# A change to a kernel

A Trainium2 kernel in raw Bass. Each change is traced through the code before it is run; then its result is given, and at the end why.

## The inputs

The reference program's inputs, by name, type and shape:

~~~text
x: float32 [4, 512, 128]
ctx_1024: float32 [4, 77, 128]
condB_tau: float32 [4]
fside_BxS2_0: float32 [4, 77]
condB_pt: float32 [4]
_lenS2: int32 [4]
L0_xcond_Wq: float32 [128, 128]
L0_xcond_bq: float32 [128]
L0_xcond_Wk: float32 [128, 128]
L0_xcond_bk: float32 [128]
L0_xcond_Wv: float32 [128, 128]
L0_xcond_bv: float32 [128]
L0_xcond_Wo: float32 [128, 128]
L0_xcond_bo: float32 [128]
L0_ffn_ln_gamma: float32 [128]
L0_ffn_ln_beta: float32 [128]
L0_ffn_Wr: float32 [8, 128]
L0_ffn_W12: float32 [8, 1024, 128]
L0_ffn_W3: float32 [8, 128, 512]
L1_xcond_Wq: float32 [128, 128]
L1_xcond_bq: float32 [128]
L1_xcond_Wk: float32 [128, 128]
L1_xcond_bk: float32 [128]
L1_xcond_Wv: float32 [128, 128]
L1_xcond_bv: float32 [128]
L1_xcond_Wo: float32 [128, 128]
L1_xcond_bo: float32 [128]
L1_ffn_w1: float32 [512, 128]
L1_ffn_conv_w: float32 [512, 1, 3]
L1_ffn_conv_b: float32 [512]
L1_ffn_w2: float32 [128, 512]
L2_xcond_W_a: float32 [128, 128]
L2_xcond_W_c: float32 [128, 256]
L2_ffn_Wqkv: float32 [6, 128, 3072]
L2_ffn_q_scale: float32 [6, 64]
L2_ffn_k_scale: float32 [6, 64]
L2_ffn_Wo: float32 [6, 1024, 128]
L2_ffn_ln_g: float32 [6, 128]
L2_ffn_ln_b: float32 [6, 128]
L2_ffn_W1: float32 [6, 128, 682]
L2_ffn_b1: float32 [6, 682]
L2_ffn_W2: float32 [6, 341, 128]
L2_ffn_b2: float32 [6, 128]
L3_xcond_Wq: float32 [128, 128]
L3_xcond_bq: float32 [128]
L3_xcond_Wk: float32 [128, 128]
L3_xcond_bk: float32 [128]
L3_xcond_Wv: float32 [128, 128]
L3_xcond_bv: float32 [128]
L3_xcond_Wo: float32 [128, 128]
L3_xcond_bo: float32 [128]
L3_ffn_Wg: float32 [8, 128]
L3_ffn_W1: float32 [8, 128, 512]
L3_ffn_b1: float32 [8, 512]
L3_ffn_W2: float32 [8, 512, 128]
L3_ffn_b2: float32 [8, 128]
~~~

## The kernel

This version passes the check below. Parts that the changes do not touch are left out, as marked.

~~~python
from contextlib import ExitStack
from itertools import chain
import numpy as np
import concourse.bass as bass
from concourse import mybir
F32 = mybir.dt.float32
BF16 = mybir.dt.bfloat16
I32 = mybir.dt.int32
U32 = mybir.dt.uint32
ALU = mybir.AluOpType
ACT = mybir.ActivationFunctionType
AX = mybir.AxisListType
B, S, D, L = 4, 512, 128, 77
NT = B * S // 128
H = 16
E = 8
DEPTH = 6
# ... lines 18 to 39 left out
        self.sem, self.n = sem, 0
# ... lines 41 to 46 left out
        self.K, self.base = K, {}
# ... lines 48 to 52 left out
    def at(self, event, n):
        return self.K.s[event], self.base[event] + n
class Memory:
# ... lines 56 to 59 left out
        self.at = 0
    def words(self, n):
        a = self.at
        self.at += n
        assert self.at <= self.words_in_all, self.at
        return self.mem[:, a:a + n]
    def tile3(self, a, b):
        return view(self.words(a * b), "p (a b) -> p a b", a=a)
    def tile4(self, a, b, c):
        return view(self.words(a * b * c), "p (a b c) -> p a b c", a=a, b=b)
class Kernel:
    def __init__(self, nc, ctx, d, kept, slots, out):
        self.nc, self.d, self.kept, self.slots, self.out = nc, d, kept, slots, out
# ... lines 73 to 76 left out
        words, tile3, tile4 = m.words, m.tile3, m.tile4
        self.X = tile3(NT, D)
        self.XN = tile3(NT, D)
        self.xT = tile3(B, 34 + S)
        self.ident = words(128)
        self.onesf = words(128)
# ... lines 83 to 91 left out
        self.rots = tile4(4, 2, 64)
        self.ctxT = tile3(B, L)
        self.tauB = words(B)
        self.ptB = words(B)
        self.lenI = words(B).bitcast(I32)
        self.lenB = words(B)
        self.idx = words(L)
        self.sel3 = words(3)
        self.st = tile3(NT, 6)
        self.mv = tile3(NT, 2)
        self.va, self.rs, self.rt = words(NT), words(NT), words(NT)
# ... lines 103 to 109 stand in the diff
        self.deltaT = words(B)
        self.dl3 = view(words(2 * 4 * L).bitcast(BF16), "p (a b c) -> p a b c", a=B, b=4)
        self.xweights("0")
        self.xweights("1")
        self.xw["3"] = self.xw["0"]
        self.w1T, self.w2T = words(512), tile3(4, 128)
        self.cvw, self.cvb = tile3(4, 3), words(4)
        self.Wa, self.WcT = words(128), tile3(2, 128)
        self.lng, self.lnb = words(1), words(1)
        self.WrT = words(E)
        self.masks = tile3(2, 64)
# ... lines 121 to 124 left out
        words = self.m.words
# ... lines 126 to 132 left out
        sem = self.s["xw" + n]
# ... lines 134 to 137 left out
    def load_l2(self, e, i):
        w, sem, d = self.l2[i % 2], self.s[f"l2_{i % 2}"], self.d
        e.dma_start(w["Wqkv"], d["Wqkv"][i]).then_inc(sem, 16)
        e.dma_start(w["Wo"], d["L2Wo"][i]).then_inc(sem, 16)
        e.dma_start(w["qs"], d["qks"][i].partition_broadcast(128)).then_inc(sem, 16)
    def l2_loaded(self, l):
        return self.s[f"l2_{l % 2}"], 48 * (l // 2 + 1)
    def load_l2f(self, e, i):
        w, sem, d = self.l2f, self.s["l2f"], self.d
        e.dma_start(w["W1"], d["W1"][i]).then_inc(sem, 16)
        e.dma_start(w["W2"][:, 0:2, :], d["W2"][i, 0:256, :].rearrange("(c p) n -> p c n", p=128)).then_inc(sem, 16)
        e.dma_start(w["W2"][0:85, 2, :], d["W2"][i, 256:341, :]).then_inc(sem, 16)
# ... lines 150 to 156 stand in the diff
        if eps is not None:
            t = v(e.tensor_scalar(a, eps[0], eps[1], None, ALU.add))
            yield
            e.wait_ge(v.sem, t)
        if least is not None:
            t = v(e.tensor_scalar(a, a, least, None, ALU.max))
            yield
            e.wait_ge(v.sem, t)
        t = v(e.tensor_scalar(yi, ai, 1, None, ALU.arith_shift_right))
        yield
        e.wait_ge(v.sem, t)
        t = v(e.tensor_scalar(yi, yi, -1.0, float(0x5F3759DF), ALU.mult, ALU.add))
# ... lines 169 to 219 left out
    for sem, value in ends:
        e.wait_ge(sem, value)
class Prologue:
    def __init__(self, K):
        self.K = K
# ... lines 225 to 227 left out
        K, d, first = self.K, self.K.d, self.K.s["first"]
# ... lines 229 to 263 left out
    def gpsimd(self, e):
        K = self.K
        e.memset(K.onesf, 1.0).then_inc(K.s["first_cleared"], 1)
# ... lines 267 to 269 left out
        K = self.K
# ... lines 271 to 278 left out
class Delta:
    def __init__(self, K, name):
        self.K, self.name = K, name
        m = K.m
        m.at = K.late
        self.dlf, self.dl1, self.dlt = (m.tile3(B, L) for _ in range(3))
# ... lines 285 to 288 left out
        K, v = self.K, self.K.v
# ... lines 290 to 306 left out
class CrossAttention:
    NW = NT // 2
    NQ = 2 * NW
    TOTALS = dict(keys_mm=1, values_mm=1, keys=1, values=4, query_bias=1, value_frame=2, keys_spread=B, rows=NT, row_bias=B,
                  rows_turned=B, cols=B, queries_mm=B, queries=B, scored=4 * NW, maxed=4 * NW, max_turn=NW, max_cols=NW,
                  lessened=4 * NQ, exped=4 * NQ, weighed=NQ, att=NW, projected=NW, added=NW)
    def __init__(self, K, n, where, before, arrive=None, last=None, delta=None, pt_where=None):
        self.K, self.n, self.before, self.arrive, self.last, self.delta = K, n, before, arrive, last, delta
        self.w = K.xw[n]
        m = K.m
        m.at = where
        words, tile3, tile4 = m.words, m.tile3, m.tile4
        self.kTs = words(B * L)
        self.kz = tile4(B, 4, L)
        self.vz = tile3(B, 512)
        self.oz = tile3(4, 32)
        self.qT = tile3(2, S)
        self.mx = [tile3(2, 128) for _ in range(2)]
# ... lines 325 to 334 left out
        self.s = s = Events(K, self.TOTALS)
        self.ends = [s.at("added", self.NW)] + ([(K.s["constants"], 1)] if last else [])
    def tensor(self, e):
        K, s, w, ps = self.K, self.s, self.w, self.K.ps
        after(e, self.before)
        e.wait_ge(K.s["xw" + self.n], 128)
        e.matmul(ps[:, 7, 0:B * L], w["Wk"], view(K.ctxT, "p b l -> p (b l)"), start=True, stop=True,
                 skip_group_check=True).then_inc(s("keys_mm"), 1)
        for b in range(B):
            o = ps[0:L, 6, 128 * b:128 * b + 128]
            e.matmul(o, K.ctxT[:, b, :], w["Wv"], start=True, stop=False, skip_group_check=True)
            last = e.matmul(o, K.onesf[0:1, 0:L], w["bv"][0:1], start=False, stop=True, skip_group_check=True)
# ... lines 347 to 374 left out
        K, s = self.K, self.s
# ... lines 376 to 379 left out
    def pe_queries(self, e, b):
        K, s = self.K, self.s
        e.wait_ge(*s.at("cols", b + 1))
        e.matmul(K.ps[:, 7, :], self.w["Wq"], K.chunk(b), start=True, stop=True,
                 skip_group_check=True).then_inc(s("queries_mm"), 1)
    def pe_score(self, e, w, k):
        K, s, b = self.K, self.s, w // 2
# ... lines 387 to 395 left out
        for x in range(2):
            j = 2 * (k % 2) + x
            p = slice(32 * j, 32 * j + 3)
            e.matmul(K.ps[:, first + x, 0:4 * L], K.ones3[p, 0:128], view(K.dl3[p, b], "p h l -> p (h l)"), start=True,
                     stop=False, skip_group_check=True)
        for x in range(2):
            j = 2 * (k % 2) + x
            p = slice(32 * j, 32 * j + 32)
            last = e.matmul(K.ps[:, first + x, 0:4 * L], self.qT[p, b % 2, 128 * t:128 * t + 128],
                            view(self.kz[p, b], "p h l -> p (h l)"), start=False, stop=True, skip_group_check=True)
        last.then_inc(s("scored"), 1)
    def pe_turn_max(self, e, w):
        K, s = self.K, self.s
# ... lines 409 to 416 left out
    def pe_less(self, e, q):
        K, s, (w, rd) = self.K, self.s, divmod(q, 2)
# ... lines 419 to 421 left out
        for x in range(2):
            i = 2 * rd + x
            for j in range(4):
# ... lines 425 to 427 left out
                e.matmul(K.ps[0:L, 2 + j, 256 * x:256 * x + 256], self.kz[p, b, i, :], self.qT[p, b % 2, cols], start=True,
                         stop=False, skip_group_check=True)
            for j in range(4):
                p = slice(32 * j, 32 * j + 32)
                last = e.matmul(K.ps[0:L, 2 + j, 256 * x:256 * x + 256], K.pick[p, i, :], self.mT[w % 2][p, :], start=False,
                                stop=True, skip_group_check=True)
                if x == 1:
                    last.then_inc(s("lessened"), 1)
    def pe_weigh(self, e, q):
        K, s, (w, rd) = self.K, self.s, divmod(q, 2)
# ... lines 438 to 444 left out
        for x in range(2):
            i = 2 * rd + x
            for j in range(4):
                h = 32 * (4 * j + i)
                e.matmul(K.ps[32 * j:32 * j + 32, 6, 0:256], self.vz[0:L, b, h:h + 32], pt[0:L, j, x, :], start=i == 0,
                         stop=i == 3, skip_group_check=True)
            for j in range(4):
                last = e.matmul(K.ps[32 * j:32 * j + 32, 6, 256:512], self.oz[0:L, i, :], pt[0:L, j, x, :], start=False,
                                stop=i == 3, skip_group_check=True)
        last.then_inc(s("weighed"), 1)
    def pe_project(self, e, w):
        K, s = self.K, self.s
# ... lines 457 to 463 left out
        for t in range(2):
            last = e.matmul(K.ps[:, 7, 128 * t:128 * t + 128], self.oT[:, 128 * t:128 * t + 128], self.w["Wo"], start=True,
                            stop=True, skip_group_check=True)
        last.then_inc(s("projected"), 1)
    def vector(self, e):
        K, s, v = self.K, self.s, self.K.v
# ... lines 470 to 528 left out
        K, ready = self.K, None
# ... lines 530 to 533 left out
    def v_max(self, e, w, k):
# ... lines 535 to 537 left out
        e.wait_ge(*s.at("scored", 4 * w + k + 1))
# ... lines 539 to 554 left out
        K, s, ps = self.K, self.s, self.K.ps
# ... lines 556 to 586 left out
        K, s = self.K, self.s
# ... lines 588 to 590 left out
        K, s = self.K, self.s
# ... lines 592 to 599 left out
        K, s = self.K, self.s
# ... lines 601 to 615 left out
def moe0_weights(K):
    K.m.at = K.base
    return K.m.tile3(E, 1024), K.m.tile4(E, 4, 128)
def moe3_weights(K):
    K.m.at = K.base
    return K.m.tile3(E, 512), K.m.tile4(E, 4, 128), K.m.tile3(E, 4), K.m.tile3(E, 128)
class Experts:
    TOTALS = dict(rows=NT, rows_turned=B, cols=B, routed=1, lessened=1, exped=1, one_hot=2, counted=1, placed=1, fetchable=1,
# ... lines 624 to 626 left out
    def __init__(self, K, tag, cap, k_major, before):
        self.K, self.tag, self.cap, self.k_major, self.before = K, tag, cap, k_major, before
        self.place_memory()
        words, tile3, tile4 = K.m.words, K.m.tile3, K.m.tile4
        self.lg, self.probs = tile3(NT, E), tile3(NT, E)
        self.extra_memory()
        self.smax, self.ssum = words(NT), words(NT)
        self.m8, self.ix, self.ixf = tile3(NT, 8), tile3(NT, 8), tile3(2, NT)
        self.oh, self.sa, self.sc, self.pre = (tile4(2, NT, E) for _ in range(4))
        self.rank, self.fits, self.wt, self.pos = (tile3(2, NT) for _ in range(4))
        self.put, self.get = (tile3(2, NT) for _ in range(2))
        self.xe = tile4(E, 5, 128)
        self.gathered = view(self.xe, "p e t d -> p (e t d)")[:, 0:2 * NT * 128].rearrange("p (k t d) -> p k t d", k=2,
                                                                                        t=NT)
        self.past_gathered = K.m.at
        self.xTe = [words(SLOTS) for _ in range(2)]
        self.hT = [tile3(4, SLOTS) for _ in range(2)]
        self.ye = [tile3(5, 128) for _ in range(2)]
        self.halves = [slice(0, (cap + 1) // 2), slice((cap + 1) // 2, cap)]
        self.s = Events(K, self.TOTALS)
# ... lines 647 to 649 left out
    def vector(self, e):
        K, s = self.K, self.s
# ... lines 652 to 658 left out
        K.v(e.tensor_scalar(self.lg, view(K.ps[:, 2, 0:NT * E], "p (t e) -> p t e", e=E), lo, hi, ALU.max, ALU.min))
# ... lines 660 to 677 left out
    def v_places(self, e):
        K, s, v, ps = self.K, self.s, self.K.v, self.K.ps
# ... lines 680 to 683 left out
        n = 2 * NT * E
        e.wait_ge(v.sem, v.n)
        for i in range(NT):
            t = v(e.max(m8[:, i, :], self.probs[:, i, :]))
        e.wait_ge(v.sem, t)
        for i in range(NT):
# ... lines 690 to 694 left out
        for k in range(2):
            e.tensor_tensor(oh[:, k], bc(K.iota8, 1, NT), bc(ixf[:, k, :], 2, E), ALU.is_equal).then_inc(s("one_hot"), 1)
# ... lines 697 to 700 left out
        for d in (1, 2, 4, 8):
            e.wait_ge(v.sem, v.n)
            v(e.tensor_tensor(dst[:, :, d:, :], src[:, :, d:, :], src[:, :, :NT - d, :], ALU.add))
# ... lines 704 to 711 left out
        if self.k_major:
            v(e.tensor_tensor(r1, r1, bc(a[:, 0, NT - 1, :], 1, NT), ALU.add))
# ... lines 714 to 736 left out
    def tensor(self, e):
        K, s, ps = self.K, self.s, self.K.ps
# ... lines 739 to 746 left out
        for i in range(NT):
            last = e.matmul(ps[:, 2, E * i:E * i + E], K.tokens(i), self.router, start=True, stop=True,
                            skip_group_check=True)
        last.then_inc(s("routed"), 1)
        n = 2 * NT * E
# ... lines 752 to 754 left out
        e.matmul(ps[:, 0, 0:n], K.lower, oh, start=True, stop=True, skip_group_check=True)
        e.matmul(ps[:, 1, 0:n], K.onesf, oh, start=True, stop=True, skip_group_check=True).then_inc(s("counted"), 1)
# ... lines 757 to 770 left out
        K, s, ps = self.K, self.s, self.K.ps
# ... lines 772 to 784 left out
    def pe_down(self, e, x):
# ... lines 786 to 791 left out
        for j in range(5):
            m = min(128, self.cap - 128 * j)
            o = self.K.ps[0:m, 6 + j // 4, 128 * (j % 4):128 * (j % 4) + 128]
            for c in range(4):
                last = e.matmul(o, self.hT[r][:, c, 128 * j:128 * j + m], self.down[:, x, c, :], start=c == 0, stop=c == 3,
                                skip_group_check=True)
# ... lines 798 to 806 left out
    def gpsimd(self, e):
        K, s = self.K, self.s
# ... lines 809 to 813 left out
        for i in range(NT):
# ... lines 815 to 830 left out
        K, s = self.K, self.s
# ... lines 832 to 841 left out
        K, v = self.K, self.K.v
# ... lines 843 to 849 left out
class SwigluExperts(Experts):
    TOTALS = dict(Experts.TOTALS, first_norm=NT, silu=8 * E)
# ... lines 852 to 862 left out
    def v_norm(self, e):
        K = self.K
        K.layernorm(e, K.X, K.XN, self.s("first_norm"))
        K.layernorm(e, K.XN, K.XN, self.s("rows"), ready=self.s.at("first_norm", NT))
# ... lines 867 to 869 left out
        K, s = self.K, self.s
# ... lines 871 to 874 left out
    def pe_up(self, e, x, c):
        s, ps = self.s, self.K.ps
        for h, z in enumerate(self.halves):
# ... lines 878 to 882 left out
            e.matmul(ps[:, k, 0:n], self.W12[:, x, 128 * c:128 * c + 128], cols, start=True, stop=True,
                     skip_group_check=True)
            e.matmul(ps[:, k + 1, 0:n], self.W12[:, x, 512 + 128 * c:640 + 128 * c], cols, start=True, stop=True,
                     skip_group_check=True).then_inc(s("up"), 1)
    def v_experts(self, e):
        s, ps = self.s, self.K.ps
        for x in range(E):
            for c in range(4):
                for h, z in enumerate(self.halves):
# ... lines 892 to 896 left out
                    e.tensor_tensor(self.hT[x % 2][:, c, z], ps[:, 2 * r + 1, 0:n], self.sg[r][:, 0:n],
# ... lines 898 to 909 left out
        K, s, ps = self.K, self.s, self.K.ps
# ... lines 911 to 937 left out
class GeluExperts(Experts):
# ... lines 939 to 945 left out
    def place_memory(self):
        K = self.K
        self.W1, self.down, self.b1, self.b2 = moe3_weights(K)
        K.m.at = max(K.m.at, K.base + 12288)
# ... lines 950 to 956 left out
        K, s = self.K, self.s
        e.wait_ge(*s.at("rows_turned", b + 1))
        e.activation(K.chunk(b), K.ps[:, 6 + b % 2, :], ACT.Copy).then_inc(s("cols"), 1)
    def pe_up(self, e, x, c):
        s = self.s
        for h, z in enumerate(self.halves):
# ... lines 963 to 965 left out
            e.matmul(self.K.ps[:, cell % 6, 0:z.stop - z.start], self.W1[:, x, 128 * c:128 * c + 128],
                     self.xTe[x % 2][:, z], start=True, stop=True, skip_group_check=True).then_inc(s("up"), 1)
    def a_experts(self, e):
        s = self.s
        e.wait_ge(*self.weights_loaded)
        for x in range(E):
            if x >= 2:
                e.wait_ge(*s.at("down", x - 1))
            for c in range(4):
                for h, z in enumerate(self.halves):
                    cell = 8 * x + 2 * c + h
                    e.wait_ge(*s.at("up", cell + 1))
                    e.activation(self.hT[x % 2][:, c, z], self.K.ps[:, cell % 6, 0:z.stop - z.start], ACT.Gelu,
                                 bias=self.b1[:, x, c:c + 1]).then_inc(s("hidden"), 1)
# ... lines 980 to 995 left out
    def v_out(self, e, x):
# ... lines 997 to 1002 left out
        e.tensor_tensor(self.ye[r][:, 0:4, :], view(ps[:, 6, :], "p (t d) -> p t d", t=4), bc(self.b2[:, x, :], 1, 4),
                        ALU.add).then_inc(s("y"), 1)
        e.tensor_tensor(self.ye[r][0:m, 4, :], ps[0:m, 7, 0:128], self.b2[0:m, x, :], ALU.add).then_inc(s("y"), 1)
class ConvMlp:
    TOTALS = dict(weight_sums=2, weight_totals=1, first_weights=1, second_weights=1, padded=2, normed=NT, rows=NT,
                  rows_turned=B, cols=B, up=NT, hidden_cols=NT, convolved=NT, activated=NT, back=NT, hidden_rows=NT,
                  rounded=NT, rounded_turn=NT, cols2=NT, down=NT, added=NT)
    def __init__(self, K, before):
        self.K, self.before = K, before
        m = K.m
        m.at = K.base
        words, tile3, tile4 = m.words, m.tile3, m.tile4
# ... lines 1015 to 1019 left out
        self.amax, self.sc1, self.inv, self.inv2 = (words(NT) for _ in range(4))
# ... lines 1021 to 1024 left out
        self.s = Events(K, self.TOTALS)
        self.ends = [self.s.at("added", NT)]
    def vector(self, e):
        K, s = self.K, self.s
# ... lines 1029 to 1044 left out
        K, s, v, ws, wm, wr, wt = self.K, self.s, self.K.v, self.ws, self.wm, self.wr, self.wt
# ... lines 1046 to 1076 left out
        K, s, v, XN = self.K, self.s, self.K.v, self.K.XN
# ... lines 1078 to 1093 left out
        K, s, v, b, c = self.K, self.s, self.K.v, n // 4, n % 4
# ... lines 1095 to 1120 left out
    def tensor(self, e):
        K, s, ps = self.K, self.s, self.K.ps
        after(e, self.before)
        e.wait_ge(*s.at("weight_sums", 2))
        e.matmul(ps[:, 0, 0:2], K.onesf, self.ws, start=True, stop=True,
                 skip_group_check=True).then_inc(s("weight_totals"), 1)
# ... lines 1127 to 1143 left out
    def pe_up(self, e, n):
# ... lines 1145 to 1149 left out
        e.matmul(self.K.ps[:, k, :], self.wq1[:, 128 * c:128 * c + 128], self.K.chunk(b), start=True, stop=True,
                 skip_group_check=True).then_inc(s("up"), 1)
# ... lines 1152 to 1173 left out
    def pe_down(self, e, i):
# ... lines 1175 to 1180 left out
        for c in range(4):
            last = e.matmul(self.K.ps[:, k, 0:128], self.q2T[:, r, c, :], self.wq2[:, c, :], start=c == 0, stop=c == 3,
                            skip_group_check=True)
        last.then_inc(s("down"), 1)
    def scalar(self, e):
        K, s, ps = self.K, self.s, self.K.ps
# ... lines 1187 to 1215 left out
        K, s = self.K, self.s
# ... lines 1217 to 1224 left out
class WindowAttention:
    TOTALS = dict(offset=1, bell=1, rows=NT, rows_turned=B, cols=B, queries_mm=B, queries=B, scored=B, lessened=B, exped=B,
                  weights=B, turned=B, weight_cols=B, weighed=B, context=B, gate=B, gated=B, added=B)
    def __init__(self, K, before):
        self.K, self.before = K, before
        m = K.m
        m.at = K.base
        words, tile3 = m.words, m.tile3
        self.st, self.en = words(B), words(B)
        self.m1, self.keep, self.neg, self.gs = (tile3(B, L) for _ in range(4))
        self.zT = tile3(B, S)
        self.sb = [tile3(4, L) for _ in range(2)]
        self.mx = words(NT)
        self.sm = words(NT)
# ... lines 1239 to 1241 left out
        self.s = Events(K, self.TOTALS)
        self.ends = [self.s.at("added", B)]
    def vector(self, e):
        K, s = self.K, self.s
# ... lines 1246 to 1258 left out
        K, s, v = self.K, self.s, self.K.v
# ... lines 1260 to 1273 left out
    def v_attend(self, e, b):
        K, s, v, k = self.K, self.s, self.K.v, b % 2
# ... lines 1276 to 1278 left out
        e.wait_ge(*s.at("scored", b + 1))
# ... lines 1280 to 1301 left out
    def tensor(self, e):
        K, s, ps = self.K, self.s, self.K.ps
# ... lines 1304 to 1309 left out
        for b in range(B):
# ... lines 1311 to 1313 left out
            e.matmul(ps[:, 6 + b % 2, :], K.Wa, K.chunk(b), start=True, stop=True,
                     skip_group_check=True).then_inc(s("queries_mm"), 1)
        for b in range(B + 4):
            if b < B:
# ... lines 1318 to 1321 left out
                for j in range(4):
                    last = e.matmul(p[:, j, :], self.zT[:, b, 128 * j:128 * j + 128], K.ctxT[:, b, :], start=True, stop=True,
                                    skip_group_check=True)
                last.then_inc(s("scored"), 1)
# ... lines 1326 to 1333 left out
            if 0 <= b - 2 < B:
# ... lines 1335 to 1338 left out
                e.matmul(ps[:, k, :], K.ctxk[0:L, x, :], self.pT[x % 2][0:L], start=True, stop=True,
                         skip_group_check=True).then_inc(s("weighed"), 1)
            if 0 <= b - 3 < B:
                self.pe_gate(e, b - 3)
    def pe_gate(self, e, b):
        K, s, r = self.K, self.s, b % 2
# ... lines 1345 to 1349 left out
        for j in range(4):
            o = K.ps[:, 6 + r, 128 * j:128 * j + 128]
            e.matmul(o, self.cT[r][:, 128 * j:128 * j + 128], K.WcT[:, 0, :], start=True, stop=False, skip_group_check=True)
            last = e.matmul(o, K.tokens(4 * b + j), K.WcT[:, 1, :], start=False, stop=True, skip_group_check=True)
        last.then_inc(s("gate"), 1)
    def scalar(self, e):
        K, s, a, ps = self.K, self.s, self.K.a, self.K.ps
# ... lines 1357 to 1384 left out
                x = b - 3
                e.wait_ge(*s.at("gate", x + 1))
                if x >= 2:
                    e.wait_ge(*s.at("added", x - 1))
                e.activation(self.th[x % 2], ps[:, 6 + x % 2, :], ACT.Tanh).then_inc(s("gated"), 1)
    def gpsimd(self, e):
        pass
    def sync(self, e):
        pass
class LocalTransformer:
    NU = 8 * DEPTH
# ... lines 1396 to 1402 stand in the diff
                  p_cols=NG, p_cols_too=NG, values_mm=4 * NU, values=4 * NU, values_shifted=16 * (2 * NU - NF),
                  weighed=2 * NG, out_cols=2 * NG, projected=NU, attention_added=NU, shift_mm=NF, mlp_shifted=NF,
                  mlp_kept=NF, mlp_rows=8 * NF, mlp_turned=2 * NF, mlp_cols=2 * NF, mlp_up=12 * NF, mlp_biased=12 * NF,
                  gelu=6 * NF, mlp_hidden=6 * NF, mlp_down=2 * NF, mlp_added=2 * NF, back=16, summed=1)
    def __init__(self, K, before):
        self.K, self.before = K, before
        m = K.m
        m.at = K.base5
        words, tile3, tile4 = m.words, m.tile3, m.tile4
        queries = words(2 * 2048)
        self.qT = [view(queries[:, 2048 * r:2048 * r + 2048], "p (b c q) -> p b c q", b=2, c=8) for r in range(2)]
        self.kT = [tile4(2, 8, 160) for _ in range(2)]
        self.VN = [tile3(2, 1024) for _ in range(2)]
        self.VS = tile3(2, 1024)
# ... lines 1417 to 1425 left out
        self.hT = tile3(3, 512), view(queries[:, 0:1536], "p (c n) -> p c n", c=3)
        self.gl = [[xn[:, 0:512], xn[:, 512:1024], words(512)],
                   [queries[:, 1536 + 512 * c:2048 + 512 * c] for c in range(3)]]
        self.s = Events(K, self.TOTALS)
# ... lines 1430 to 1440 left out
    def beside(self, hl, w, when):
        f = hl - 1
        if hl + 1 < self.NF:
            if (w, when) in ((5, 0), (6, 0)):
                yield "turn_x", hl + 1, w - 5
            if (w, when) == (4, 2) and hl % 2 == 1:
                yield "tables", (hl + 1) // 2, 0
        if f >= 0:
            yield from {(0, 2): [("shift", f, 0)], (1, 0): [("stats", f, 0)], (1, 4): [("guess", f, 0)], (1, 3): [("norm", f, 0)],
                        (2, 1): [("turn", f, 0), ("turn", f, 1)], (2, 2): [("up", f, 0)], (3, 1): [("up", f, 1)],
                        (3, 2): [("up", f, 2)], (4, 0): [("gate", f, 0)], (4, 1): [("down", f, 0), ("up", f, 3)],
                        (4, 2): [("up", f, 4)], (5, 0): [("up", f, 5), ("gate", f, 1)],
                        (5, 1): [("down", f, 1)]}.get((w, when), [])
# ... lines 1454 to 1461 stand in the diff
            for i in range(4):
                self.pe_rotate(e, r, i)
        for n in range(4):
            self.pe_values(e, 0, n)
        for r in range(2):
            for i in range(4):
                self.pe_by_feature(e, r, i)
        for i in range(4):
            self.pe_rotate(e, 2, i)
        for g in range(self.NG + 1):
            u, half = divmod(g, 2)
            hl, w = divmod(g, 8)
            this, last, turned, placed = g < self.NG, g >= 1, g + 3 < self.NG, g + 2 < self.NG
# ... lines 1475 to 1500 left out
        f = self.NF - 1
# ... lines 1502 to 1520 left out
    def pe_turn_x(self, e, hl, bb, k):
        s, b = self.s, 2 * (hl % 2) + bb
        if hl < 2:
            e.wait_ge(*s.at("x_normed", 8 * (b // 2) + 8))
        else:
            e.wait_ge(*s.at("mlp_added", 2 * (hl - 2) + bb + 1))
        after(e, self.freed[k])
        self.K.turn_rows(e, self.K.X, b, k).then_inc(s("x_turned"), 1)
        self.freed[k] = [s.at("x_cols", 2 * (2 * hl + bb) + 2)]
    def pe_rotate(self, e, r, i):
# ... lines 1531 to 1533 left out
        if i == 0 and t4 == 0:
            e.wait_ge(*s.at("x_cols", 2 * (2 * hl + bb) + 2))
            e.wait_ge(*self.K.l2_loaded(l))
        after(e, self.freed[o])
        e.matmul(self.K.ps[:, o, :], self.columns(u, bb), self.K.l2[l % 2]["Wqkv"][:, 512 * i:512 * i + 512], start=True,
                 stop=True, skip_group_check=True).then_inc(s("qk"), 1)
        self.freed[o] = [s.at("rotated_half", 4 * r + i + 1)]
    def pe_values(self, e, u, n):
# ... lines 1542 to 1544 left out
        after(e, self.freed[k])
        e.matmul(self.K.ps[:, k, :], self.columns(u, bb), self.K.l2[l % 2]["Wqkv"][:, 2048 + 512 * j:2560 + 512 * j],
                 start=True, stop=True, skip_group_check=True).then_inc(s("values_mm"), 1)
        self.freed[k] = [s.at("values", 4 * u + n + 1)]
    def pe_by_feature(self, e, r, i):
# ... lines 1550 to 1553 left out
        after(e, self.freed[o])
# ... lines 1555 to 1558 left out
        self.freed[o] = [s.at("placed", 4 * r + i + 1)]
    def pe_scores(self, e, g):
# ... lines 1561 to 1566 left out
        for odd in range(2):
            after(e, self.freed[3 + odd])
            e.matmul(ps[:, 3 + odd, :], self.K.identb, mask, start=True, stop=False, skip_group_check=True)
        for c2 in range(4):
            for wi, wn in enumerate(self.windows(g)):
                for odd in range(2):
                    for bb in range(2):
                        for hp in range(2):
                            c, row, at = 2 * c2 + odd, 64 * bb + 32 * (hp ^ odd), 128 * c2 + 64 * wi
                            last = e.matmul(ps[row:row + 32, 3 + odd, at:at + 64],
                                            self.qT[ur][64 * hp:64 * hp + 64, bb, c, 32 * wn:32 * wn + 32],
                                            self.kT[ur][64 * hp:64 * hp + 64, bb, c, 32 * wn:32 * wn + 64], start=False,
                                            stop=c2 == 3 and wi == 1, skip_group_check=True)
                    if c2 == 3 and wi == 1:
                        last.then_inc(s("scored"), 1)
        for odd in range(2):
            self.freed[3 + odd] = [s.at("lessened", 2 * g + odd + 1)]
    def pe_turn_p(self, e, g, j):
# ... lines 1585 to 1587 left out
        after(e, self.freed[k])
# ... lines 1589 to 1592 left out
        self.freed[k] = [s.at("p_cols_too" if j else "p_cols", g + 1)]
    def pe_weigh(self, e, g):
# ... lines 1595 to 1602 left out
        after(e, self.freed[7])
        after(e, self.freed[6])
        for bb in range(2):
            for c in range(8):
                for wi in range(2):
                    for hp in range(2):
                        keys, at = slice(64 * wi, 64 * wi + 64), 256 * bb + 32 * c
                        last = e.matmul(ps[64 * hp:64 * hp + 64, 7 - wi, at:at + 32],
                                        src[keys, bb, 128 * c + 64 * hp:128 * c + 64 * hp + 64],
                                        self.PT[keys, c % 2, c // 2, bb, hp ^ c % 2, :], start=True, stop=True, skip_group_check=True)
                    if bb == 1 and c == 7:
                        last.then_inc(s("weighed"), 1)
        self.freed[7] = [s.at("out_cols", 2 * g + 1)]
        self.freed[6] = [s.at("out_cols", 2 * g + 2)]
# ... lines 1617 to 1619 left out
    def pe_project(self, e, u):
# ... lines 1621 to 1623 left out
        after(e, self.freed[3])
        for bb in range(2):
            for c in range(8):
                last = e.matmul(ps[:, 3, 128 * bb:128 * bb + 128], self.oT[:, c, bb, :], self.K.l2[l % 2]["Wo"][:, c, :],
                                start=c == 0, stop=c == 7, skip_group_check=True)
        last.then_inc(s("projected"), 1)
        self.freed[3] = [s.at("attention_added", u + 1)]
    def pe_shift(self, e, f):
# ... lines 1632 to 1637 left out
        after(e, self.freed[7])
        e.matmul(ps[:, 7, :], self.K.shiftm, X[:, c, 64:128], start=True, stop=False, skip_group_check=True)
        e.matmul(o[:, :, 1:4, :], self.K.carrym, xs[:, :, 0:3, :], start=False, stop=True,
                 skip_group_check=True).then_inc(s("shift_mm"), 1)
        self.freed[7] = [s.at("mlp_shifted", f + 1)]
    def pe_turn(self, e, f, bb):
        s, k = self.s, 7 - bb
        e.wait_ge(*s.at("mlp_rows", 8 * f + 4 * bb + 4))
        after(e, self.freed[k])
# ... lines 1647 to 1649 left out
        self.freed[k] = [s.at("mlp_cols", 2 * f + bb + 1)]
    def pe_up(self, e, f, n):
        s, ps, (bb, c) = self.s, self.K.ps, divmod(n, 3)
        b, m, W1 = 2 * (f % 2) + bb, self.CHUNKS[c], self.K.l2f["W1"]
# ... lines 1654 to 1656 left out
        after(e, self.freed[6])
        e.matmul(ps[0:m, 6, :], W1[:, 341 + 128 * c:341 + 128 * c + m], cols, start=True, stop=True,
                 skip_group_check=True).then_inc(s("mlp_up"), 1)
        after(e, self.freed[4])
        e.matmul(ps[0:m, 4, :], W1[:, 128 * c:128 * c + m], cols, start=True, stop=True,
                 skip_group_check=True).then_inc(s("mlp_up"), 1)
        self.freed[6] = [s.at("mlp_biased", 12 * f + 2 * n + 1)]
        self.freed[4] = [s.at("mlp_biased", 12 * f + 2 * n + 2)]
    def pe_down(self, e, f, bb):
        s, ps, z = self.s, self.K.ps, self.z(f, bb)
        e.wait_ge(*s.at("mlp_hidden", 6 * f + 3 * bb + 3))
        after(e, self.freed[7])
# ... lines 1669 to 1677 stand in the diff
        return bb if f == self.NF - 1 else 0
    def vector(self, e):
        K, s = self.K, self.s
        after(e, self.before)
        K.layernorm(e, K.X, K.X, s("x_normed"), before_write=s.at("kept", 16))
        self.extra = iter(())
        self.mlp_root = self.unit_root = 0
        for r in range(2):
            for i in range(4):
                self.v_rotate(e, r, i)
            self.v_unit(e, r)
        for i in range(4):
            self.v_rotate(e, 2, i)
        for g in range(self.NG + 1):
            u, half = divmod(g, 2)
            hl, w = divmod(g, 8)
            this, last, turned, placed = g < self.NG, g >= 1, g + 3 < self.NG, g + 2 < self.NG
# ... lines 1695 to 1718 left out
        f = self.NF - 1
# ... lines 1720 to 1726 left out
        e.wait_ge(*s.at("mlp_added", 2 * self.NF))
# ... lines 1728 to 1742 left out
    def v_rotate(self, e, r, i):
        K, s, v, (u, bb) = self.K, self.s, self.K.v, divmod(r, 2)
# ... lines 1745 to 1749 left out
        if i == 0 and t4 == 0:
            e.wait_ge(*s.at("tables", 6 * l + 6))
        if r >= 2 and j == 0:
            e.wait_ge(*s.at("by_feature", 4 * (r - 2) + 2 * k + 2))
        e.wait_ge(*s.at("squared", 4 * r + i + 1))
# ... lines 1755 to 1799 left out
    def v_scores(self, e, g, odd):
# ... lines 1801 to 1803 left out
        e.wait_ge(*s.at("scored", 2 * g + odd + 1))
# ... lines 1805 to 1838 left out
        K, s, v, bp = self.K, self.s, self.K.v, f % 2
# ... lines 1840 to 1850 left out
        K = self.K
# ... lines 1852 to 1856 left out
        K, s, bp = self.K, self.s, f % 2
# ... lines 1858 to 1862 left out
                            ALU.mult).then_inc(s("mlp_rows"), 1)
    def v_gate(self, e, f, bb):
        s, z = self.s, self.z(f, bb)
        for c, m in enumerate(self.CHUNKS):
            e.wait_ge(*s.at("gelu", 6 * f + 3 * bb + c + 1))
            e.tensor_tensor(self.hT[z][0:m, c, :], self.hT[z][0:m, c, :], self.gl[z][c][0:m],
                            ALU.mult).then_inc(s("mlp_hidden"), 1)
    def v_down(self, e, f, bb):
        e.wait_ge(*self.s.at("mlp_down", 2 * f + bb + 1))
        self.K.add_rows(e, 2 * (f % 2) + bb, 7, self.s("mlp_added"))
    def scalar(self, e):
# ... lines 1874 to 1880 stand in the diff
            for i in range(4):
                self.a_rotate(e, r, i)
            self.a_guess(e, r)
        for n in range(4):
            self.a_values(e, 0, n)
        for r in range(2):
            self.a_by_feature(e, r)
        for i in range(4):
            self.a_rotate(e, 2, i)
        for g in range(self.NG + 1):
            u, half = divmod(g, 2)
            hl, w = divmod(g, 8)
            this, last, turned, placed = g < self.NG, g >= 1, g + 3 < self.NG, g + 2 < self.NG
# ... lines 1894 to 1922 left out
        f = self.NF - 1
# ... lines 1924 to 1945 left out
    def a_turn_x(self, e, hl, bb, k):
        K, s, b = self.K, self.s, 2 * (hl % 2) + bb
        if hl >= 2:
            e.wait_ge(*s.at("mlp_up", 12 * (hl - 2) + 6 * bb + 6))
        e.wait_ge(*s.at("x_turned", 2 * hl + bb + 1))
        e.activation(K.xT[0:64, b, 32:32 + S], K.ps[0:64, k, :], ACT.Copy).then_inc(s("x_cols"), 1)
        e.activation(K.xT[64:128, b, 33:32 + S], K.ps[64:128, k, 0:S - 1], ACT.Copy).then_inc(s("x_cols"), 1)
    def a_rotate(self, e, r, i):
        s, k, j = self.s, i // 2, i % 2
        e.wait_ge(*s.at("qk", 4 * r + i + 1))
        if j == 0 and 2 * r + k >= 1:
            e.wait_ge(*s.at("square_sums", 2 * r + k))
        e.activation(self.SQ[:, 512 * j:512 * j + 512], self.K.ps[:, (0, 1, 2, 5)[i], :], ACT.Square
                     ).then_inc(s("squared"), 1)
# ... lines 1960 to 1967 left out
    def a_by_feature(self, e, r):
        s, ps, (u, bb) = self.s, self.K.ps, divmod(r, 2)
        ur = u % 2
        if u >= 2:
            e.wait_ge(*s.at("scored", 4 * u - 4))
# ... lines 1973 to 1991 left out
        K, s, a = self.K, self.s, self.K.a
# ... lines 1993 to 2018 left out
                     ).then_inc(s("mlp_shifted"), 1)
    def a_turn(self, e, f, bb):
        K, s, b = self.K, self.s, 2 * (f % 2) + bb
        if bb == 0:
            e.wait_ge(K.s["l2f"], 112 * (f // 2 + 1))
            e.wait_ge(*s.at("values_mm", 16 * (f + 1)))
        e.wait_ge(*s.at("mlp_turned", 2 * f + bb + 1))
        e.activation(K.xT[:, b, 33:33 + S], K.ps[:, 7 - bb, :], ACT.Identity, bias=K.l2f["b"], scale=K.l2f["g"]
                     ).then_inc(s("mlp_cols"), 1)
    def a_up(self, e, f, n):
        s, ps, (bb, c) = self.s, self.K.ps, divmod(n, 3)
# ... lines 2030 to 2036 stand in the diff
        elif c == 0:
            e.wait_ge(*s.at("mlp_turned", 2 * f + 2))
            if f >= 1:
                e.wait_ge(*s.at("mlp_down", 2 * f))
        e.wait_ge(*s.at("mlp_up", 12 * f + 2 * n + 1))
        e.activation(self.gl[z][c][0:m], ps[0:m, 6, :], ACT.Identity, bias=b1[0:m, 3 + c:4 + c]).then_inc(s("mlp_biased"), 1)
        e.wait_ge(*s.at("mlp_up", 12 * f + 2 * n + 2))
        e.activation(self.hT[z][0:m, c, :], ps[0:m, 4, :], ACT.Identity, bias=b1[0:m, c:c + 1]).then_inc(s("mlp_biased"), 1)
    def a_gate(self, e, f, bb):
        s, z = self.s, self.z(f, bb)
        for c, m in enumerate(self.CHUNKS):
            e.wait_ge(*s.at("mlp_biased", 12 * f + 6 * bb + 2 * c + 2))
            e.activation(self.gl[z][c][0:m], self.gl[z][c][0:m], ACT.Gelu).then_inc(s("gelu"), 1)
        e.preload_act_table_set("natural_log_exp_and_others")
    def gpsimd(self, e):
        K, s = self.K, self.s
# ... lines 2053 to 2058 stand in the diff
                self.p_rotate(e, r, i)
            self.p_unit(e, r)
        for i in range(4):
            self.p_rotate(e, 2, i)
        self.p_pad(e, 0)
        for g in range(self.NG + 1):
            u, half = divmod(g, 2)
            hl, w = divmod(g, 8)
            this, last, turned, placed = g < self.NG, g >= 1, g + 3 < self.NG, g + 2 < self.NG
            if turned:
                self.p_rotate(e, g + 3, 0)
                self.p_rotate(e, g + 3, 1)
# ... lines 2071 to 2074 left out
            if this:
                f3 = view(self.PB[g % 2], "p o c w j -> p (o c w) j")
                e.wait_ge(*s.at("inverses", g + 1))
                e.tensor_tensor(f3, f3, bc(self.sms[g % 2], 2, 64), ALU.mult).then_inc(s("soft"), 1)
            if turned:
                self.p_rotate(e, g + 3, 3)
            if placed and half == 1:
                self.p_pad(e, u + 1)
            if this:
                for what, f, n in self.beside(hl, w, 2):
                    if what == "shift":
                        self.p_kept(e, f)
# ... lines 2087 to 2092 stand in the diff
        if l >= 1:
            e.wait_ge(*s.at("rotated_half", 64 * l))
        for k in range(2):
            e.tensor_tensor(self.CT[:, :, k, :], K.rotc[:, :, k, :], bc(w["qs"][:, k, :], 1, 4),
                            ALU.mult).then_inc(s("tables"), 1)
            for a in range(2):
                e.tensor_tensor(self.SN[:, :, k, 32 * a:32 * a + 32], K.rots[:, :, k, 32 * a:32 * a + 32],
                                bc(w["qs"][:, k, 32 - 32 * a:64 - 32 * a], 1, 4), ALU.mult).then_inc(s("tables"), 1)
    def p_rotate(self, e, r, i):
        s, k, j = self.s, i // 2, i % 2
        t1, cols = self.T1[r % 2][k], slice(512 * j, 512 * j + 512)
        e.wait_ge(*s.at("rotated_half", 4 * r + i + 1))
# ... lines 2105 to 2112 left out
    def p_pad(self, e, u):
        s, ur = self.s, u % 2
        if u >= 2:
            e.wait_ge(*s.at("scored", 4 * u - 4))
# ... lines 2117 to 2122 left out
        K, s, bp = self.K, self.s, f % 2
# ... lines 2124 to 2127 left out
    def sync(self, e):
        K, s = self.K, self.s
        rows = K.kept.rearrange("(t p) d -> p t d", p=128)
        after(e, self.before)
        e.dma_start(rows, K.X).then_inc(s("kept"), 16)
        for g in range(self.NG + 1):
            u, half = divmod(g, 2)
            hl, w = divmod(g, 8)
            this, last = g < self.NG, g >= 1
            if half == 0 and last and (u - 1) % 8 == 7 and (u - 1) // 8 + 2 < DEPTH:
                l = (u - 1) // 8
                e.wait_ge(*s.at("projected", u))
                e.wait_ge(*s.at("tables", 6 * l + 6))
# ... lines 2141 to 2148 left out
            if this and hl >= 2 and hl % 2 == 0 and w == 5 and hl // 2 < DEPTH:
                e.wait_ge(*s.at("mlp_down", 2 * (hl - 1) + 2))
                K.load_l2f(e, hl // 2)
        e.wait_ge(*s.at("mlp_added", 2 * self.NF))
# ... lines 2153 to 2155 left out
        self.K, self.experts = K, experts
    def vector(self, e):
        K = self.K
# ... lines 2159 to 2163 left out
        K = self.K
# ... lines 2165 to 2172 left out
class LoadLast:
    def __init__(self, K, before):
        self.K, self.before = K, before
    def sync(self, e):
        K = self.K
        after(e, self.before)
        W1, W2, b1, b2 = moe3_weights(K)
        for x in range(E):
            e.dma_start(W1[:, x, :], K.d["L3W1"][x]).then_inc(K.s["moe3"], 16)
            e.dma_start(W2[:, x], K.d["L3W2"][x].rearrange("(c p) n -> p c n", p=128)).then_inc(K.s["moe3"], 16)
        e.dma_start(b1, K.d["L3b1"]).then_inc(K.s["moe3"], 16)
        e.dma_start(b2, K.d["L3b2"].partition_broadcast(128)).then_inc(K.s["moe3"], 16)
# ... lines 2185 to 2187 left out
def build(nc, d, kept, slots, out):
    ctx = ExitStack()
    with ctx:
        K = Kernel(nc, ctx, d, kept, slots, out)
# ... lines 2192 to 2230 left out
        def _(e):
            for stage in stages:
                stage.sync(e)
            for name, count in (("first", 128), ("xw0", 128), ("delta", 16), ("later", 176), ("zero", 160), ("moe0", 256),
                                ("xw1", 128), ("small", 160), ("l2_0", 144), ("l2_1", 144), ("l2f", 112 * DEPTH),
                                ("kept", 16), ("back", 16), ("moe3", 288), ("xw3", 128), ("delta3", 16), ("again", 32),
                                ("stored0", 128), ("stored1", 128), ("put", 1024)):
                e.wait_ge(K.s[name], count)
def constants():
# ... lines 2240 to 2257 left out
    return dict(
# ... lines 2259 to 2265 left out
def layout(i):
# ... lines 2267 to 2271 left out
    for n in "013":
        for k in "qkvo":
            a[f"L{n}W{k}"] = c(i[f"L{n}_xcond_W{k}"].T)
        for k in "qk":
# ... lines 2276 to 2288 left out
    a["Wqkv"], a["W1"], a["W2"] = i["L2_ffn_Wqkv"], i["L2_ffn_W1"], i["L2_ffn_W2"]
    a["L2Wo"] = c(i["L2_ffn_Wo"].reshape(DEPTH, 8, 128, D).transpose(0, 2, 1, 3))
    b1 = np.zeros((DEPTH, 128, 6), np.float32)
    for k in range(2):
        for n, rows in enumerate((128, 128, 85)):
            b1[:, :rows, 3 * k + n] = i["L2_ffn_b1"][:, 341 * k + 128 * n:341 * k + 128 * n + rows]
    a["b1"] = b1
    a["ln_g"], a["ln_b"] = i["L2_ffn_ln_g"].reshape(DEPTH, D, 1), i["L2_ffn_ln_b"].reshape(DEPTH, D, 1)
    a["b2"] = i["L2_ffn_b2"].reshape(DEPTH, 1, D)
# ... lines 2298 to 2303 left out
def declare(nc, arrays):
    d = {k: nc.dram_tensor("in_" + k, v.shape, mybir.dt.from_np(v.dtype), kind="ExternalInput").ap()
         for k, v in arrays.items()}
    kept = nc.dram_tensor("kept", (B * S, D), F32, kind="Internal").ap()
    out = nc.dram_tensor("out_x", (B * S, D), F32, kind="ExternalOutput").ap()
    slots = {k: nc.dram_tensor(k, (E * SLOTS, D), F32, kind="Internal").ap() for k in ("x0", "y0", "x3", "y3")}
    return d, kept, slots, out
# ... lines 2311 to 2318 left out
~~~

## The check

Each version is built for the chip and then run in the instruction-level simulator with its race detector on. The run must end, and the outputs must be finite and agree with the reference within bounds. A version can fail by a data race, a semaphore race, a deadlock, NaN or inf, wrong values, a read of memory that it has not written, or a refusal by the build. The simulator fills memory that was never written with NaN and refuses most reads of bytes that still belong to an earlier tile.

## Change 1, to the kernel above

~~~diff
--- before.py
+++ after.py
@@ -103,7 +103,7 @@
         self.xw = {}
         self.WgT = words(E)
         self.l2 = [dict(Wqkv=words(3072), Wo=tile3(8, 128), qs=tile3(2, 64)) for _ in range(2)]
-        self.l2f = dict(W1=words(682), W2=tile3(3, 128), b1=words(6), g=words(1), b=words(1), b2=words(128))
+        self.l2f = dict(W1=words(682), W2=tile3(3, 128), b1=words(6), g=words(1), b=words(1))
         self.base5 = m.at
         self.ctxk = tile3(B, D)
         self.pick = tile3(4, L)
@@ -150,7 +150,7 @@
         e.dma_start(w["b1"], d["b1"][i]).then_inc(sem, 16)
         e.dma_start(w["g"], d["ln_g"][i]).then_inc(sem, 16)
         e.dma_start(w["b"], d["ln_b"][i]).then_inc(sem, 16)
-        e.dma_start(w["b2"][0:1], d["b2"][i]).then_inc(sem, 16)
+        e.dma_start(w["W2"][85:86, 2, :], d["b2"][i]).then_inc(sem, 16)
     def root_steps(self, e, y, a, tmp, least=None, eps=None):
         v = self.v
         yi, ai = y.bitcast(I32), a.bitcast(I32)
@@ -1396,7 +1396,7 @@
     NG = 2 * NU
     NF = 2 * DEPTH
     CHUNKS = (128, 128, 85)
-    TOTALS = dict(cleared=2, kept=16, x_normed=NT, x_turned=2 * NF, x_cols=4 * NF, tables=6 * DEPTH, qk=4 * NG, squared=4 * NG,
+    TOTALS = dict(cleared=4, kept=16, x_normed=NT, x_turned=2 * NF, x_cols=4 * NF, tables=6 * DEPTH, qk=4 * NG, squared=4 * NG,
                   clamped=NG, guessed=NG, mlp_variance=NF, mlp_guessed=NF,
                   rotated_half=4 * NG, rotated=4 * NG, square_sums=2 * NG, q_unit=NG, k_unit=NG, by_feature=4 * NG,
                   placed=4 * NG, padded=NU, scored=2 * NG, lessened=2 * NG, exped=NG, inverses=NG, soft=NG, p_turned=2 * NG,
@@ -1454,8 +1454,8 @@
     def tensor(self, e):
         K, s = self.K, self.s
         after(e, self.before)
-        e.wait_ge(*s.at("cleared", 2))
-        self.freed = {k: [s.at("cleared", 2)] for k in range(8)}
+        e.wait_ge(*s.at("cleared", 3))
+        self.freed = {k: [s.at("cleared", 3)] for k in range(8)}
         for bb in range(2):
             self.pe_turn_x(e, 0, bb, 6 + bb)
         for r in range(2):
@@ -1669,9 +1669,9 @@
         for j in range(4):
             o = ps[:, 7, 128 * j:128 * j + 128]
             for c, m in enumerate(self.CHUNKS):
-                e.matmul(o, self.hT[z][0:m, c, 128 * j:128 * j + 128], self.K.l2f["W2"][0:m, c, :], start=c == 0, stop=False,
-                         skip_group_check=True)
-            last = e.matmul(o, self.K.onesf[0:1, :], self.K.l2f["b2"][0:1], start=False, stop=True, skip_group_check=True)
+                m = 86 if c == 2 else m
+                last = e.matmul(o, self.hT[z][0:m, c, 128 * j:128 * j + 128], self.K.l2f["W2"][0:m, c, :], start=c == 0,
+                                stop=c == 2, skip_group_check=True)
         last.then_inc(s("mlp_down"), 1)
         self.freed[7] = [s.at("mlp_added", 2 * f + bb + 1)]
     def z(self, f, bb):
@@ -1874,7 +1874,7 @@
         s = self.s
         after(e, self.before)
         e.preload_act_table_set("natural_log_exp_and_others")
-        e.wait_ge(*s.at("cleared", 2))
+        e.wait_ge(*s.at("cleared", 3))
         for bb in range(2):
             self.a_turn_x(e, 0, bb, 6 + bb)
         for r in range(2):
@@ -2030,7 +2030,7 @@
         z, m, b1 = self.z(f, bb), self.CHUNKS[c], self.K.l2f["b1"]
         if z == 1:
             if c == 0:
-                e.wait_ge(*s.at("scored", 2 * self.NG))
+                e.wait_ge(*s.at("cleared", 4))
         elif c == 0 and bb == 1:
             e.wait_ge(*s.at("mlp_hidden", 6 * f + 3))
             e.wait_ge(*s.at("mlp_down", 2 * f + 1))
@@ -2053,6 +2053,7 @@
         after(e, self.before)
         e.memset(K.xT[:, :, 32:33], 0.0).then_inc(s("cleared"), 1)
         e.memset(self.VS, 0.0).then_inc(s("cleared"), 1)
+        self.p_ones(e, 0)
         self.p_tables(e, 0)
         for r in range(2):
             for i in range(4):
@@ -2087,6 +2088,10 @@
                     elif what == "tables":
                         self.p_tables(e, f)
         self.p_kept(e, self.NF - 1)
+        e.wait_ge(*s.at("scored", 2 * self.NG))
+        self.p_ones(e, 1)
+    def p_ones(self, e, z):
+        e.memset(self.hT[z][:, 2, :], 1.0).then_inc(self.s("cleared"), 1)
     def p_tables(self, e, l):
         K, s, w = self.K, self.s, self.K.l2[l % 2]
         e.wait_ge(*K.l2_loaded(l))
~~~

### Trace

**Step 1. The diff, hunk by hunk.**
- Memory: `l2f` loses `b2=words(128)`, so `base5` and everything allocated after it move down by 128 words.
- `load_l2f`: the b2 DMA now targets `w["W2"][85:86, 2, :]` and still adds 16 to `l2f`.
- `TOTALS`: `cleared` goes from 2 to 4.
- `tensor`: the opening wait and the initial `freed` values go from `cleared` 2 to 3.
- `pe_down`: chunk 2 contracts over 86 rows. The `onesf` x `b2` matmul is gone, and `stop` and `last` move to c == 2. Bank 7.
- `scalar`: the opening wait goes from 2 to 3.
- `a_up`, z == 1, c == 0: the wait on `scored` 2*NG becomes `cleared` 4.
- `gpsimd` start: `p_ones(e, 0)` follows the two clears.
- `gpsimd` end: a wait for `scored` 2*NG, then `p_ones(e, 1)`. The new method memsets `hT[z][:, 2, :]` to 1.0.

**Step 2. Arithmetic of the folded bias.** The old group did three matmuls with K = 128, 128, 85, plus K = 1 with `onesf[0:1, :]` against `b2[0:1]`. The new third matmul has lhsT `hT[z][0:86, 2, 128j:128j+128]` and rhs `W2[0:86, 2, :]`. Row 85 contributes 1.0 * b2[n] to every token if row 85 of `hT` is 1.0. Both operands start at partition 0 with 86 rows and the output is 128 x 128 in bank 7, so the shapes are legal. `start` is set at c = 0 and `stop` at c = 2, and `last` is assigned on every trip, so it is the c = 2 matmul at j = 3. `m` is rebound only inside the trip.

**Step 3. Is W2 row 85 written before the read, and by one writer?** The weights DMA writes `W2[0:85, 2, :]`; the bias writes only partition 85. They are disjoint, so their unordered completion does not matter. The source `d["b2"][i]` comes from an array reshaped to `(DEPTH, 1, D)`, hence [1, 128], equal to the destination. The counted DMAs are W1, two for W2, b1, g, b, b2: 7 * 16 = 112. `a_turn` waits `112 * (f // 2 + 1)`, and PE reaches `pe_down` through `mlp_hidden`, downstream of that scalar wait. The full multiple of 16 means the data landed.

**Step 4. Can a reload overwrite row 85 while it is read?** Reload happens at even hl >= 2, w == 5, after `mlp_down` 2*(hl-1)+2. For hl = 2 that is 4, the two groups of f = 0 and the two of f = 1. The increment sits on the final matmul, which reads row 85 itself, and matmuls complete in program order. For hl = 10 the count is 20, through f = 9. Closed by `e.wait_ge(*s.at("mlp_down", 2 * (hl - 1) + 2))`.

**Step 5. Does row 85 of `hT[0]` hold 1.0 at every read?** `p_ones(e, 0)` writes 128 partitions x 512 columns. Printed writers afterwards are `a_up`, `self.hT[z][0:m, c, :]`, and `v_gate`, the same rows; with c = 2, m = 85, they cover rows 0 to 84. Chunks 0 and 1 use other columns. Thus f = 0, f = 5 and f = 11 with bb = 0 all find the same ones. `hT[0]` is its own `tile3(3, 512)`, not `queries`. Lines 1417 to 1425 are left out, so an alias created there cannot be checked.

**Step 6. Is the first memset ordered with the scalar writes and the PE reads?** GpSimd issues three memsets, each adding 1. Scalar waits for 3 before any work, so `a_up` follows the memset. PE also waits for 3. Vector reaches `hT[0]` through `gelu`. Could the fourth increment satisfy the wait for 3 early? It follows `scored` 192, which needs PE past its own wait for 3, so value 3 can only mean the first three. The GpSimd memset also follows `after(e, self.before)`, the same guard as the `VS` clear, though what those ends cover is in left-out lines.

**Step 7. Which call uses `hT[1]`?** `z` returns bb only if f == NF - 1 = 11, so only f = 11, bb = 1. `hT[1]` is `queries[:, 0:1536]`, and its chunk 2 is words 1024 to 1535, inside `qT[0]` (0 to 2047). `gl[1]` is words 1536 to 3071, crossing into `qT[1]`. NU = 48, so the last even unit 46 uses `qT[0]` and unit 47 uses `qT[1]`. A memset before those scores would destroy queries.

**Step 8. Does the end wait protect it?** `scored` increments twice per g, and NG = 96 gives 192. The last increment is on the final matmul of g = 95, so every read of `qT` is done, and the writes that PE waited for precede them. `e.wait_ge(*s.at("scored", 2 * self.NG))` stands directly before `p_ones(e, 1)`.

**Step 9. The removed scalar wait.** Scalar at f = 11, n = 3 previously waited for `scored` 192 before writing `gl[1]` and `hT[1]`. `cleared` 4 comes from the memset issued after GpSimd passed that same 192, so the old order is implied. The memset also completes before scalar writes rows 0 to 84. For the reverse suspicion, ones overwriting live hidden values, `e.wait_ge(*s.at("cleared", 4))` closes it. PE and vector inherit the order through `mlp_biased`, `gelu` and `mlp_hidden`.

**Step 10. Deadlock?** Before its last wait GpSimd runs `p_kept(e, self.NF - 1)`, whose waits are left out. By its name and `mlp_kept`, it serves the shift of f = 11, which precedes norm, turn and `a_up` of that f. `scored` 192 depends on attention of g = 95, not on `a_up(11, 3)`. Nothing printed makes GpSimd need scalar beyond that call, and no GpSimd work in this stage follows `p_ones(e, 1)`. No cycle is visible.

**Step 11. Later stages and space.** The last `mlp_added` depends on `cleared` 4, so the memset cannot run into the next stage. Memory shrinks by 512 bytes per partition, and regions from `base5` upward shift together. `cleared` total 4 matches four increments. A left-out wait on `cleared` 2, or a left-out use of `l2f["b2"]`, cannot be seen.

**Step 12. Weighing.** No fault follows from the printed lines. The riskiest new access is the memset of `hT[1]` over `qT[0]`; it is closed by the wait for `scored` 192 before it and by scalar's wait for `cleared` 4 after it. The remaining doubt is an unseen alias or an unseen reader in the `hT[0]` region at stage start. The forecast is a pass.

Verdict before the run: it passes the check (chance of passing: 88 in 100).

### Result

The version passed the check. It also gave the right result on a Trainium2 chip.

## Why change 1 passed

A near version failed with a data race:

~~~text
RaceCondition: Serialization hazard (Pool instruction with Q7 core 4 writing SBUF partitions 64-79 then Pool instruction with Q7 core 0 writing SBUF partitions 64-79): the earlier instruction is Pool instruction #88 and engine Pool is only synchronized with Pool instructions through #86 when the current instruction issues; two Q7 cores both reading, or both writing, the same 16 SBUF partitions at the same time can corrupt data and hang the Pool engine (seen on trn2 hardware). Make the Pool engine wait for the earlier instruction's completion before it issues the current one.
Earlier instruction:
[cut]
~~~

From that version to this one:

~~~diff
--- before.py
+++ after.py
@@ -2092,5 +2092,5 @@
         self.p_ones(e, 1)
     def p_ones(self, e, z):
-        e.memset(self.hT[z][64:128, 2, :], 1.0).then_inc(self.s("cleared"), 1)
+        e.memset(self.hT[z][:, 2, :], 1.0).then_inc(self.s("cleared"), 1)
     def p_tables(self, e, l):
         K, s, w = self.K, self.s, self.K.l2[l % 2]
~~~

The easiest place to break was the new Pool memset beside its Pool neighbours. `self.p_ones(e, 0)` directly follows `e.memset(self.VS, 0.0)`, with no Pool wait between them. `e.memset(self.hT[z][:, 2, :], 1.0)` starts at partition 0, so core k serves partitions 16k to 16k+15, as it does for the full-height `VS`. Each group of 16 partitions therefore keeps one core across both instructions.

The near version wrote `self.hT[z][64:128, 2, :]`. Cores are counted from the operand's start partition, so core 0 took partitions 64-79, which core 4 serves in a full-height memset. The message names exactly those cores, both writing, with Pool synchronized with itself only through #86 while the earlier instruction is #88. That instruction is likely the `VS` memset. The tensors differ, but the rule concerns the partitions. It comes from the message; the Trainium skill's GPSIMD page adds that consecutive Pool instructions are no barrier between cores.

The ones reach row 85 ahead of its readers: PE and scalar wait for `s.at("cleared", 3)`. For `hT[1]`, which lies over `qT[0]`, GpSimd waits for `scored` 2 * 96 = 192 and scalar for `cleared` 4.

The trace in hindsight. The forecast was right, but the trace never asked which Q7 core serves which partitions. Steps 5 and 6 record the 128-partition memset and the three back-to-back Pool memsets, yet treat only their order against scalar, PE and vector. The risk that the near version shows was left unclosed. Steps 7 to 9 rightly closed the overlay of `hT[1]` on `qT[0]`.

Recounted: 7 * 16 = 112, NG = 96, 192 for `scored`, 4 and 20 for `mlp_down`, and 128 words = 512 bytes.

Steps 5, 6, 10 and 11 left doubts on omitted lines: an alias of `hT[0]`, the coverage of `self.before`, the waits in `p_kept`, and another use of `cleared` or `b2`. The pass settles that none caused a failure in the checked run.

To carry over. When a change adds a Pool memset next to other Pool instructions with no wait between them, compare start partitions: a written operand starting at 64 beside a full-height written one starting at 0 puts two Q7 cores, both writing, on the same 16 partitions, even in different tensors.
